# A change to a kernel

A Trainium2 kernel in raw Bass. Each change is traced through the code before it is run; then its result is given, and at the end why.

## The inputs

From the reference program:

~~~python
kernel_name = 'mk_gnn_preln_d4_gnn_r16_a83d61'
~~~

The reference program's inputs, by name, type and shape:

~~~text
x: float32 [3125, 128]
src: int32 [50000]
dst: int32 [50000]
edge_weight: float32 [50000]
L0_gnn_W0: float32 [128, 64]
L0_gnn_b0: float32 [64]
L0_gnn_W1: float32 [128, 64]
L0_gnn_b1: float32 [64]
L0_gnn_fc0: float32 [64, 1]
L0_gnn_bf0: float32 [1]
L0_gnn_fc1: float32 [64, 1]
L0_gnn_bf1: float32 [1]
L1_gnn_W_lin: float32 [128, 128]
L1_gnn_b_lin: float32 [128]
L1_gnn_W_att: float32 [256, 4]
L1_gnn_b_att: float32 [4]
L2_gnn_Wq1: float32 [128, 512]
L2_gnn_bq1: float32 [512]
L2_gnn_Wk1: float32 [128, 512]
L2_gnn_bk1: float32 [512]
L2_gnn_Wv1: float32 [128, 512]
L2_gnn_bv1: float32 [512]
L2_gnn_Ws1: float32 [128, 512]
L2_gnn_bs1: float32 [512]
L2_gnn_Wq2: float32 [512, 256]
L2_gnn_bq2: float32 [256]
L2_gnn_Wk2: float32 [512, 256]
L2_gnn_bk2: float32 [256]
L2_gnn_Wv2: float32 [512, 256]
L2_gnn_bv2: float32 [256]
L2_gnn_Ws2: float32 [512, 128]
L2_gnn_bs2: float32 [128]
L3_gnn_ln_gamma: float32 [128]
L3_gnn_ln_beta: float32 [128]
L3_gnn_W: float32 [128, 256]
L3_gnn_b: float32 [128]
~~~

## The kernel

This version passes the check below. Parts that the changes do not touch are left out, as marked.

~~~python
import concourse.bass as bass
from concourse import mybir
from contextlib import ExitStack
class Steps:
    def __init__(self, eng, sem, i, per, first=0):
        self.eng, self.sem, self.start, self.per, self.n = eng, sem, i * per + first, per, 0
    def did(self, ins):
        self.n += 1
        ins.then_inc(self.sem, 1)
    def link(self, ins):
        self.did(ins)
        self.eng.wait_ge(self.sem, self.start + self.n)
    def end(self):
        assert self.n == self.per, (self.n, self.per)
def gnn_stack(nc, a, out):
    f32, bf16, i32 = mybir.dt.float32, mybir.dt.bfloat16, mybir.dt.int32
    ALU, ACT, AX = mybir.AluOpType, mybir.ActivationFunctionType, mybir.AxisListType.X
    ds = bass.ds
    x_in, src_in, dst_in, w_in = a["x"], a["src"], a["dst"], a["edge_weight"]
    P, F = 128, 128
    N, E = x_in.shape[0], src_in.shape[0]
    NB = -(-N // P)
    NFULL = N // P
    NREST = N - NFULL * P
    NP = NB * P
    J = 400
    HU = 8
# ... lines 28 to 31 left out
    S4 = 4
    U = S4 * HU
    G = -(-(E // P + NB) // U)
    T = G * U
    TQ = T // 4
    TP = T + 1 + (P * J - E) // P
    CB = 5
    CH = NB // CB
    CN = CB * P
    BIG = float(2.0 ** 120)
# ... lines 42 to 52 stand in the diff
    WN = 32
# ... lines 54 to 59 left out
    with ctx:
        def sb(name, shape, dt=f32):
            return ctx.enter_context(nc.sbuf_tensor(name, shape, dt))
        def sem(name):
            return ctx.enter_context(nc.semaphore(name))
        def dram(name, shape, dt=f32):
            return nc.dram_tensor(name, shape, dt, kind="Internal").ap()
        RW = (3, 2)
        rec_dram = [dram("rec_by_src", [P * TP, RW[0]]), dram("rec_by_dst", [P * TP, RW[1]])]
        loT_dram = [dram("loT_src", [J, P], bf16), dram("loT_dst", [J, P], bf16)]
# ... lines 70 to 75 stand in the diff
        t_h2 = dram("t_h2", [NP, F])
# ... lines 77 to 81 left out
        acc = sb("acc", [P, NB, 512])
# ... lines 83 to 86 left out
        alpha = sb("alpha", [P, T, 4])
        ident = sb("ident", [P, P])
        iota_f = sb("iota_f", [P, P])
        pidx = sb("pidx", [P, 1])
# ... lines 91 to 94 left out
        def view(base, at, shape, dt=f32):
# ... lines 96 to 107 left out
        def carve(at, shape, dt=f32):
            return view(work, at, shape, dt)
# ... lines 110 to 112 left out
        ring140 = carve(0, [U, 140])
# ... lines 114 to 118 left out
        l0_small = carve(9920, [6, 32])
        relB = carve(10240, [2, HU * P], bf16)
# ... lines 121 to 133 left out
        assert (NB - 1) * 4 * PER + PER <= STRIP
# ... lines 135 to 145 stand in the diff
        base_lo = carve(10496, [2, HU * 25], bf16)
# ... lines 147 to 169 left out
        relF = bigf[:, t0 + 4 * T:t0 + 5 * T]
# ... lines 171 to 173 left out
        relTs = view(bigf, o1, [4, P], bf16)
        dloTs = view(bigf, o1 + 256, [4, P], bf16)
# ... lines 176 to 198 left out
        node_pos = sb("node_pos", [P, NB], i32)
        deg = [sb("degree_out", [P, NB]), sb("degree_in", [P, NB])]
# ... lines 201 to 215 left out
        XR = 4 * P
# ... lines 217 to 221 left out
        tot = view(accf, 3076, [4, XR])
        pw = view(accf, 5124, [4, XR])
        run = view(accf, 7172, [4, XR])
        keyR = accf[:, 9220:9220 + XR]
# ... lines 226 to 228 left out
        shown = carve(0, [XR, 8])
# ... lines 230 to 232 left out
        hT = carve(1920, [CN])
# ... lines 234 to 239 left out
        ps = ctx.enter_context(nc.psum_tensor("ps", [P, 8, 512], f32))
        psf = ps[:, :, :].rearrange("p a b -> p (a b)")
# ... lines 242 to 244 left out
        records_sum = ps[:, 7, 0:T]
# ... lines 246 to 252 stand in the diff
        tmN = sb("tmN", [P, NB])
        rest = view(accf, 12000, [NB, 4])
# ... lines 255 to 258 left out
        q2 = bigf[:, 0:2 * NP].rearrange("p (b f) -> p b f", f=256)
# ... lines 260 to 266 stand in the diff
        ws2 = carve(9600, [4, 128])
# ... lines 268 to 278 left out
        bv_part = carve(6528, [512], bf16)
# ... lines 280 to 291 left out
        bv4 = view(h2T, 2688, [4, 128])[0:12]
# ... lines 293 to 299 stand in the diff
        qk_b = sb("qk_b", [P, 4])
# ... lines 301 to 304 left out
        bf_b = sb("bf_b", [P, 2])
# ... lines 306 to 308 left out
        s_w0 = sem("weights0_loaded")
        s_pad = sem("pads_set")
        s_filled = sem("rec_dram_filled")
        s_sc = [sem(f"scattered{k}") for k in range(NS)]
        s_cp = sem("scatter_slots_filled")
        s_scd = sem("scatter_order_done")
        s_gate = sem("gate")
        s_rec = sem("rec_back")
        s_relf = sem("rel_compact")
        s_relp = sem("rel_transposed")
        s_rele = sem("rel_evac")
        s_relw = sem("rel_written")
# ... lines 321 to 323 left out
        s_dloB = s_rows[2:4]
        s_gath = [sem(f"gathered{k}") for k in range(S4)]
        s_out = sem("out_written")
        s_wt = sem("weights_loaded")
        s_wT = sem("weights_transposed")
        s_wTe = sem("weights_transposed_copied")
        NWT = 38
# ... lines 331 to 340 left out
        def ph(name):
            if name not in made:
# ... lines 343 to 349 stand in the diff
        RING = {"L1C": 0, "L2A": HALVES, "L2C": 2 * HALVES, "L2D": 3 * HALVES + XH, "L2F": 4 * HALVES + XH}
        CLOSED = {"L0h1": 1, "L0h2": 2, "L1C": 3, "L2F": 4, "L3": 5}
        KEPT = {"v1": 1, "L0h1": 2, "L1C": 3, "L2C": 4}
        SCORED = {"L1": 1, "L2A": 2, "L2D": 3}
        BANKS = [range(b, min(b + 4, NB)) for b in range(0, NB, 4)]
        NBK = len(BANKS)
        TURNED = {"n0": 0, "n1": CH + 1, "n2": CH + NBK + 2, "n3": 2 * CH + NBK + 3, "n4": 3 * CH + NBK + 4}
# ... lines 357 to 368 left out
        SENT = [[NG // NS - (h == NS - 1), GROUPS_BY_DST // NS + (h < GROUPS_BY_DST % NS)] for h in range(NS)]
        VALUES = [sum(SENT[g]) * HU * 16 + CB * 16 for g in range(NS)]
# ... lines 371 to 383 left out
        def half_no(i, h):
            return i * S4 + h
# ... lines 386 to 408 left out
        def loaded_blocks(engine, o, i, h):
            return [b for c in (0, QU) for b in nc.values_load_multi_w_load_instructions(
                blk[o][0:1, ds(i * U + h * HU + c, QU)], engines=[engine], min_val=0, max_val=NB - 1,
                skip_runtime_bounds_check_because="the sort counts block ends and takes the minimum with NB - 1")[1]]
        def tiles_of(i, h):
            return ds(i * U + h * HU, HU)
        def each_half(eng, half):
            with eng.Fori(0, G) as i:
                for h in range(S4):
                    half(i, h)
# ... lines 419 to 424 left out
        def ahead(eng, first, then):
            first(0, 0)
            with eng.Fori(0, G - 1) as i:
                for h in range(S4):
                    first(*((i, h + 1) if h < S4 - 1 else (i + 1, 0)))
                    then(i, h)
            for h in range(S4):
                if h < S4 - 1:
                    first(G - 1, h + 1)
# ... lines 434 to 439 stand in the diff
            for to, edges, loaded in ((kI, src_in, ph("sources_loaded")), (oI, dst_in, s_key), (wF, w_in, s_key)):
                sp.dma_start(to[:, 0:JM], edges[0:P * JM].rearrange("(p j) -> p j", j=JM)).then_inc(loaded, 16)
                sp.dma_start(to[0:EP, JM:JE], edges[P * JM:E].rearrange("(p j) -> p j", j=HU)).then_inc(loaded, 16)
# ... lines 443 to 492 left out
            def records_back(o):
                sp.wait_ge(s_scd, o + 1)
# ... lines 495 to 532 stand in the diff
                sp.wait_ge(ph("node_filled"), FILLED["n2"] + i + 1)
# ... lines 534 to 633 left out
        def _(pool):
# ... lines 635 to 649 left out
            def gate(s, n):
                pool.wait_ge(s, n)
                pool.sem_inc(s_gate, 1)
            def scatter(o):
# ... lines 654 to 668 left out
                def group(i, h, nxt, free):
                    gate(s_cp, (o * (NG - 1) + i * NS + h) * 2 + 2)
                    send(h, range(0, QU))
                    if nxt:
                        slots(*nxt, free)
                    send(h, range(QU, HU))
                last = max(SENT[h][o] for h in range(NS)) - 1
                final = sum(SENT[h][o] > last for h in range(NS))
# ... lines 677 to 683 stand in the diff
                    group(last, h, (last, h + 1) if h < final - 1 else None, True)
# ... lines 685 to 690 stand in the diff
                    pool.sem_inc(ph("ring_free"), S4)
                def slots(i, h, again):
                    if again:
                        pool.wait_ge(s_gath[h], (r * G + i) * HU * 16)
                        pool.sem_inc(s_gate, 1)
                    nc.gpsimd.tensor_copy(idx_slot[:, h * HU:(h + 1) * HU],
                                          rec[o][:, tiles_of(i, h), 0].bitcast(i32)).then_inc(ph("indices"), 1)
                def fetch(h, ks):
                    for k in ks:
                        to = kv_slots(h)[:, k, :] if name == "L2D" else landing[:, h * HU + k, 0:width]
                        nc.gpsimd.indirect_dma_start(
                            to, None, table,
                            bass.IndirectOffsetOnAxis(ap=idx_slot[:, h * HU + k:h * HU + k + 1], axis=0)).then_inc(s_gath[h], 16)
                def half(i, h, nxt, again):
                    gate(ph("indices"), r * G * S4 + half_no(i, h) + 1)
                    if name in RING:
                        gate(ph("ring_free"), RING[name] + half_no(i, h) + 1)
                        if name == "L2A" and not (isinstance(i, int) and i == 0):
                            gate(s_rows[h], copied(i - 1, h))
                        if name == "L2D" and not (isinstance(i, int) and i == 0):
                            gate(s_rows[h], values_copied(i - 1, h))
                        if name == "L2D" and isinstance(i, int) and i == 0 and h >= 2:
                            gate(ph("n2b_evac"), NB + 2 + (h - 1) * HU)
                    elif not (isinstance(i, int) and i == 0):
                        gate(sig(name, "_product"), nth(name, i, h) + 1)
                    fetch(h, range(0, QU))
                    if nxt:
                        slots(*nxt, again)
                    fetch(h, range(QU, HU))
                slots(0, 0, r > 0)
                for stored, n in ready:
                    gate(stored, n)
                for h in range(S4):
                    half(0, h, (0, h + 1) if h < S4 - 1 else (1, 0), r > 0 or h == S4 - 1)
                with pool.Fori(1, G - 1) as i:
                    for h in range(S4):
                        half(i, h, (i, h + 1) if h < S4 - 1 else (i + 1, 0), True)
                for h in range(S4):
                    half(G - 1, h, (G - 1, h + 1) if h < S4 - 1 else None, True)
# ... lines 730 to 736 left out
            for b in range(NB):
                nc.gpsimd.indirect_dma_start(
# ... lines 739 to 745 stand in the diff
            gate(ph("extra_numbers"), 1)
            gate(ph("tile_cols_kept"), 1)
            for to, c in ((picks, 0), (passed, 1)):
                for q in range(4):
                    nc.gpsimd.tensor_scalar(to[0:TQ, q, :], extra_no[0:TQ, :], tile_cols[0:TQ, c, q:q + 1], None, ALU.is_ge).then_inc(ph("extra_numbers"), 1)
# ... lines 751 to 801 left out
        def _(dve):
# ... lines 803 to 805 left out
            def bc(v, n):
                return v.unsqueeze(len(v.shape)).to_broadcast(list(v.shape) + [n])
# ... lines 808 to 1021 left out
                dve.sem_inc(ph("rel_ready"), 1)
# ... lines 1023 to 1027 left out
            dve.sem_inc(ph("node_turned"), 1)
# ... lines 1029 to 1040 left out
            dve.sem_inc(ph("dlo_ready"), 1)
# ... lines 1042 to 1049 stand in the diff
            link(V.tensor_copy(acc[:, :, 64:F], psum_blocks[:, :, 64:F]))
            link(V.tensor_copy(acc[:, :, 128], weights_sum))
            dve.sem_inc(ph("kept"), 1)
            link(V.tensor_copy(acc[:, :, 0:64], psum_blocks[:, :, 0:64]))
            dve.sem_inc(ph("kept"), 1)
# ... lines 1055 to 1067 left out
                dve.sem_inc(ph("l0e_sum"), 1)
# ... lines 1069 to 1080 left out
            def statistics(stage, wait=None):
# ... lines 1082 to 1091 left out
                dve.wait_ge(ph("node_root"), ROOTS["statistics"] + VARS[stage] + 1)
# ... lines 1093 to 1110 stand in the diff
            link(V.tensor_tensor(att_rows[:, 0:4], att_rows[:, 0:4], battb[:, :], ALU.add))
            scores_of = ps[:, 7, 0:NB * 8].rearrange("p (b f) -> p b f", f=8)
            for n, bank in enumerate(BANKS):
                part = slice(bank[0], bank[-1] + 1)
                dve.wait_ge(ph("node_mm"), MM["n1"] + n + 1)
                link(V.tensor_tensor(xl[:, part, :], psum_blocks[:, part, :], rows3[:, 3:4, :].to_broadcast([P, len(bank), F]), ALU.add))
            link(V.tensor_tensor(node1[:, :, 0:4], scores_of[:, :, 0:4],
# ... lines 1118 to 1132 stand in the diff
                return V.tensor_scalar(dst, relB[:, h % 2, :], pidx[:, 0:1], None, ALU.is_equal)
            def scores_first(i, h):
# ... lines 1135 to 1145 stand in the diff
                s = h % 2
# ... lines 1147 to 1162 stand in the diff
                keyI, endI = (accf[:, 3940 + 432 * n:3940 + 432 * n + T].bitcast(i32) for n in range(2))
# ... lines 1164 to 1221 left out
            def softmax(n, H, show):
                R = TQ
                keep, brk, lead, notlead, trail, nottrail = masks(n)
                (CONT, _, A1, B1, AN, BN, CNN, RUN, CR, DR) = (rows[0:H, k, :] for k in range(2, 12))
                dve.sem_inc(ph("sm_scores"), 1)
# ... lines 1227 to 1234 stand in the diff
                mf, ml = ps[0:H, 5, 3 * P:3 * P + R], ps[0:H, 5, 2 * P:2 * P + R]
# ... lines 1236 to 1264 left out
                def merge(h):
                    link(V.scalar_tensor_tensor(tot[0:R, h, :], lead, ps[0:R, 6, h:h + 1], tot[0:R, h, :], ALU.mult, ALU.add))
                    link(V.scalar_tensor_tensor(tot[0:R, h, :], trail, ps[0:R, 6, 8 + h:9 + h], tot[0:R, h, :], ALU.mult, ALU.add))
# ... lines 1268 to 1274 stand in the diff
                    if h:
                        inverse(h - 1)
                inverse(H - 1)
# ... lines 1278 to 1286 stand in the diff
                V.tensor_reduce(v, ps[:, 7, 0:HU * 12].rearrange("p (k c f) -> p k f c", c=3, f=4), AX,
                                ALU.add).then_inc(ph(name + "_read"), 1)
                dve.wait_ge(ph(name + "_read"), half_no(i, h) + 2)
# ... lines 1290 to 1296 left out
            def messages(i, h):
# ... lines 1298 to 1306 left out
                dve.wait_ge(ph("L1C_exp"), half_no(i, h) + 1)
                s.link(V.tensor_tensor(z, pE[:, h % 2, :, 0:4], g[:, :, 136:140], ALU.mult))
                m = g[:, :, 0:F].rearrange("p k (h c) -> p k h c", h=4)
# ... lines 1310 to 1316 stand in the diff
            ahead(dve, messages_first, messages)
            dve.wait_ge(ph("closed"), CLOSED["L1C"])
            link(V.tensor_tensor(x[:, :, :], x[:, :, :], psum_blocks, ALU.add))
            dve.sem_inc(ph("kept"), 1)
            dve.sem_inc(ph("node_turned"), 1)
# ... lines 1322 to 1351 left out
                    V.tensor_tensor(prod[:, k, :].rearrange("p (h c) -> p h c", h=4), q, g, ALU.mult).then_inc(sig("L2A", "_multiplied"), 1)
# ... lines 1353 to 1361 left out
                V.tensor_tensor(alpha[:, tiles_of(i, h), :], aS[:, sl, :], pl, ALU.add).then_inc(sig("L2A", "_scored"), 1)
# ... lines 1363 to 1435 left out
            dve.sem_inc(ph("kept"), 1)
# ... lines 1437 to 1473 left out
                    V.tensor_tensor(q, q, kv_slots(h)[:, k, 0:256], ALU.mult).then_inc(sig("L2D", "_multiplied"), 1)
# ... lines 1475 to 1481 left out
                V.tensor_copy(alpha[:, tiles_of(i, h), 0:2], aS[:, sl, 0:2]).then_inc(sig("L2D", "_scored"), 1)
# ... lines 1483 to 1503 left out
            dve.sem_inc(ph("sums_zero"), 1)
# ... lines 1505 to 1524 left out
            dve.sem_inc(ph("node_turned"), 1)
# ... lines 1526 to 1546 left out
            dve.sem_inc(ph("sums_zero"), 1)
            sweep_one_hots("L3", 1, False)
            dve.wait_ge(ph("closed"), CLOSED["L3"])
            dve.sem_inc(ph("node_turned"), 1)
# ... lines 1551 to 1559 left out
        def _(act):
# ... lines 1561 to 1581 left out
            with act.Fori(0, CH) as i:
# ... lines 1583 to 1586 left out
                A.activation(hT, psf[:, 0:CN], ACT.Copy).then_inc(ph("node_hT"), 1)
                act.wait_ge(ph("node_mm"), MM["n0"] + i + 2)
                act.wait_ge(ph("node_stored"), STORED["n0"] + i + 1)
                A.activation(vs.rearrange("p b f -> p (b f)"), psf[:, 1024:1024 + CN], ACT.Copy).then_inc(ph("n0_evac"), 1)
            act.wait_ge(ph("keyT_written"), 16)
# ... lines 1592 to 1605 stand in the diff
            A.activation(wkT[:, :, 0:F], ps[:, 6, :].rearrange("p (h f) -> p h f", h=4), ACT.Copy)
            A.activation(bq1T[:, :], bq1T[:, :], ACT.Copy, scale=ROOTD)
            A.activation(wlinT, ps[:, 5, 256:384], ACT.Copy)
            A.activation(w3T[:, :, :].rearrange("p a b -> p (a b)"), ps[:, 5, 0:256], ACT.Copy).then_inc(s_wTe, 1)
# ... lines 1610 to 1615 left out
            A.activation(qk_rows[:, 0:3, :].rearrange("p h f -> p (h f)"), ps[:, 5, 0:387], ACT.Copy)
# ... lines 1617 to 1622 stand in the diff
                act.wait_ge(ph("node_stats"), VARS[stage] * 2 + 2)
            def norm(stage, i, to, what, x_):
                for b in range(i * CB, (i + 1) * CB):
                    A.activation(to[:, b, :], x_[:, b, :], what, bias=shift[:, b:b + 1], scale=inv[:, b:b + 1]).then_inc(ph("node_normed"), 1)
# ... lines 1627 to 1639 left out
            def softmax(n, H, show, factor=1.0):
                if n == 1:
                    act.wait_ge(ph("tile_tables"), 2)
                    A.activation(tile_cols[0:TQ, :, :].rearrange("p c q -> p (c q)"), ps[0:TQ, 4, 0:12], ACT.Copy).then_inc(ph("tile_cols_kept"), 1)
                for h in range(H):
                    act.wait_ge(ph("sm_steps"), sm_step(n, "shifted", h))
# ... lines 1646 to 1652 stand in the diff
                        A.activation(alpha[:, :, h].rearrange("p (r q) -> p q r", q=4),
                                     ps[:, h, 0:T].rearrange("p (q r) -> p q r", q=4), ACT.Copy, scale=factor).then_inc(ph("sm_back"), 1)
                        if n == 1:
                            act.wait_ge(ph("sm_returned"), sm_turned_back(n, h, True))
# ... lines 1657 to 1664 stand in the diff
# ... lines 1665 to 1688 left out
            act.sem_inc(sig("L2A", "_scored"), 2)
# ... lines 1690 to 1750 left out
        def _(pe):
# ... lines 1752 to 1817 left out
            def sweep_sums(name, o, width, degrees=False):
                product = sig(name, "_product")
                credit(pe, name, "_product", S4)
                open_sums(7)
                def half(i, h):
                    blocks = loaded_blocks(mybir.EngineType.PE, o, i, h)
                    pe.wait_ge(sig(name, "_onehot"), nth(name, i, h) + 1)
                    pe.wait_ge(s_gath[h], gathered(name, i))
                    for k in range(HU):
                        b = blocks[k]
                        s = h * HU + k
                        if degrees:
                            M.matmul(weights_sum[:, ds(b, 1)], oh[:, s, :], one_column[:, :], start=False, stop=False)
                        ins = M.matmul(psum_blocks[:, ds(b, 1), 0:width], oh[:, s, :], ring[:, h * HU + k, 0:width].unsqueeze(1),
                                       start=False, stop=False)
                    ins.then_inc(product, 1)
                    if PER_HALF.get(name, 0) and not (isinstance(i, int) and i == 0):
                        add_records(name, i, h)
                if name == FIRST_MOVING:
                    pe.sem_inc(ph("records_added"), MOST)
                    M.matmul(records_sum, zero_b[:, 0:P], zero_b[:, 0:T], start=True, stop=False)
                (but_first if PER_HALF.get(name, 0) else each_half)(pe, half)
                if name == "L0h2":
                    M.matmul(records_sum[:, 0:1], zero_b[:, 0:P], zero_b[:, 0:1], start=False, stop=True)
                close_sums(7).then_inc(ph("closed"), 1)
# ... lines 1843 to 1870 left out
            def rel_transpose(v, bank):
                for q in range(4):
# ... lines 1873 to 1901 stand in the diff
                M.transpose(ps[:, 6, h * P:(h + 1) * P], wk1[:, h * P:(h + 1) * P], ident[:, :])
            for h in range(2):
                M.transpose(ps[:, 5, h * P:(h + 1) * P], w3[:, h * P:(h + 1) * P], ident[:, :])
            M.transpose(ps[:, 5, 256:384], wlin[:, :], ident[:, :]).then_inc(s_wT, 1)
# ... lines 1906 to 1912 left out
# ... lines 1913 to 1918 stand in the diff
                    last = M.transpose(psum_blocks[:, b, :], h_all[:, b, :], ident[:, :])
                last.then_inc(ph("node_turned"), 1)
            for n, bank in enumerate(BANKS):
                pe.wait_ge(ph("node_hT"), HT["n1"] + n + 1)
# ... lines 1923 to 1928 left out
            pe.sem_inc(ph("L1_picked"), 2)
# ... lines 1930 to 1949 stand in the diff
                    last = M.transpose(ps[0:TQ, 4, q * P:(q + 1) * P], keyS.rearrange("p (r q) -> p r q", q=4)[:, :, q], ident[:, :])
                last.then_inc(ph("sm_keys_turned"), 1)
                if n == 1:
                    M.matmul(ps[:, 6, 0:T], ident[:, 0:1].to_broadcast([P, P]), keyS, start=True, stop=True).then_inc(ph("tile_tables"), 1)
# ... lines 1954 to 1956 left out
            def softmax(n, H, show):
# ... lines 1958 to 1984 left out
                if not show:
                    for h in range(H):
# ... lines 1987 to 1990 left out
                        if n == 1:
                            if h >= 2:
                                pe.wait_ge(ph("extras_back"), h - 1)
# ... lines 1994 to 2000 stand in the diff
                pe.wait_ge(ph(name + "_read"), half_no(i, h) + 1)
                table = node12[:, :, :, :].rearrange("p b c f -> p b (c f)")
# ... lines 2003 to 2006 left out
            def blocks_of(o, i, h):
# ... lines 2008 to 2014 stand in the diff
# ... lines 2015 to 2018 left out
            def sums_c(i, h):
                m = half_no(i, h)
                blocks = blocks_of(1, i, h)
# ... lines 2022 to 2052 left out
            pe.sem_inc(sig("L2A", "_looked"), 2)
            pe.sem_inc(ph("L2A_summed"), HU)
            pe.sem_inc(sig("L2A", "_multiplied"), HU)
            pe.sem_inc(sig("L2A", "_reduced"), HU)
# ... lines 2057 to 2134 left out
                pe.sem_inc(sig("L2D", "_looked"), 1)
# ... lines 2136 to 2211 left out
~~~

## The check

Each version is built for the chip and then run in the instruction-level simulator with its race detector on. The run must end, and the outputs must be finite and agree with the reference within bounds. A version can fail by a data race, a semaphore race, a deadlock, NaN or inf, wrong values, a read of memory that it has not written, or a refusal by the build. The simulator fills memory that was never written with NaN and refuses most reads of bytes that still belong to an earlier tile. The race detector takes semaphore waits and drains, with what follows from them, as order. Queue order serves between TensorE's matmuls and transposes, except in the row-tile case below; on another engine it does not order a compute instruction's write after an earlier compute instruction's read, whatever the distance. It also counts as data races, when nothing orders them, two engines on one PSUM bank and 32-partition quadrant, reads included; two matmuls from different row tiles of one tiling mode into one bank and quadrant; and two Pool instructions in which different Q7 cores both read or both write the same 16 partitions, the cores being counted from each operand's start partition. A wait on an engine's compute instruction covers its earlier compute instructions. Most reads of SBUF or PSUM bytes last written under another tensor's name are refused, padding included.

## Change 1, to the kernel above

~~~diff
--- before.py
+++ after.py
@@ -42,11 +42,12 @@
     NG = J // HU
     NS = 5
     JQ = J // 4
-    PER_HALF = {"L0h1": 2, "L0h2": 4}
+    PER_HALF = {"L0h1": 1, "L0h2": 3}
     MOST = max(PER_HALF.values())
     MOVED = (G - 1) * 4 * sum(PER_HALF.values())
     MOVED_FROM = {"L0h1": 0, "L0h2": (G - 1) * 4 * PER_HALF["L0h1"]}
     GROUPS_BY_DST = (JE - MOVED) // HU
+    OWN_BEFORE_LAST = 1
     FIRST_MOVING = "L0h1" if PER_HALF["L0h1"] else "L0h2"
     FIRST_MOVED = JE - MOVED
     assert FIRST_MOVED == GROUPS_BY_DST * HU
@@ -70,6 +71,8 @@
         relT_dram = [dram("relT_by_src", [T, P], bf16), dram("relT_by_dst", [T, P], bf16)]
         dloT_dram = dram("dloT_by_src", [T, P], bf16)
         pos_dram = dram("softmax_by_position", [T * P, 8])
+        own_dram = dram("own_scores_by_position", [T * P + 1, 4])
+        t_own = dram("own_scores", [NP, 4])
         t_v0 = dram("t_v0", [NP, F])
         t_v1 = dram("t_v1", [NP, 65])
         t_xl = dram("t_xl", [NP, 140])
@@ -135,11 +138,11 @@
         prod = view(accf, 3076, [HU, 512])
         ohv = carve(8192, [2 * HU, P])
         zero_f = carve(10752, [512], bf16)
-        ohTr = carve(0, [2, HU * P], bf16)
+        own = carve(6528, [512, 4])
         ohTd = carve(2048, [2, HU * P], bf16)
-        dloB = carve(4096, [2, HU * P], bf16)
-        ohhi1 = carve(5120, [2, HU * 26])
-        pick1 = carve(5568, [HU * 104])
+        dloB = relB
+        ohhi1 = carve(5120, [2, HU * NB])
+        pick1 = carve(5568, [HU * 4 * NB])
         looked = sb("looked", [P, 2, HU * 4])
         relw = sb("relw", [P, 2, HU, 5])
         base_hi = carve(10240, [2, HU * 25], bf16)
@@ -246,7 +249,9 @@
         psum_blocks = psf[:, 0:NP].rearrange("p (b f) -> p b f", f=P)
         node1 = sb("node1", [P, NB, 16])
         node12 = sb("node12", [P, NB, 3, 4], bf16)
-        node11 = sb("node11", [P, NB, 3, 4], bf16)
+        by_block12 = sb("by_block12", [P, 3, 4, NB], bf16)
+        own_pos = sb("own_pos", [P, NB], i32)
+        first_key = sb("first_key", [P, 1], i32)
         sums = sb("sums", [P, NB, 4])
         tile_no = sb("tile_no", [P, 4])
         tile_cols = sb("tile_cols", [P, 3, 4])
@@ -260,7 +265,7 @@
         s2 = bigf[:, 2 * NP:3 * NP].rearrange("p (b f) -> p b f", f=F)
         kv = [bigf[:, at:at + CB * 512].rearrange("p (b f) -> p b f", f=512) for at in (3 * NP, 2 * NP)]
         hT_all = accf[:, NP:2 * NP]
-        wlinT = carve(5120, [P])
+        wlinT = carve(10752, [P])
         OVERWRITTEN = 2 * HU
         flT = carve(5120, [2, CN], bf16)
         wkv2 = carve(7552, [4, 512])
@@ -293,7 +298,7 @@
         bv12 = sb("bv12", [12, 4, 128], bf16)
         third = sb("third", [12, 4])
         w3 = h2T[:, 1440:1696]
-        wqT = carve(4608, [4, P])
+        wqT = carve(10240, [4, P])
         wkT = view(h2T, 1696, [4, 129])
         qk_w = wq1
         wq2 = [view(wq1, 0, [2, 256]), view(qk_rows[:, :, :].rearrange("p h f -> p (h f)"), 0, [2, 256])]
@@ -343,7 +348,7 @@
                 made[name] = sem(name)
             return made[name]
         rounds = {n: r for r, n in enumerate(("L0h1", "L0h2", "L1C", "L2A", "L2D", "L3"))}
-        rel_rounds = {n: r for r, n in enumerate(("L1", "L1C", "L2A", "L2D"))}
+        rel_rounds = {n: r for r, n in enumerate(("L1C", "L2A", "L2D"))}
         EARLIER = {"L0h2": 1, "L3": 2, "L2D": 1}
         SHARED = {"L0h1": "sum", "L0h2": "sum", "L3": "sum", "L2A": "dot", "L2D": "dot"}
         HALVES = G * S4
@@ -434,6 +439,8 @@
                 then(G - 1, h)
         def bases_of(i, s):
             return before_tile[:, :, ds(i * 2 * HU + s * HU, HU)].rearrange("p b k -> p k b")
+        def found_scores(s):
+            return psf[:, s * 1024:(s + 1) * 1024].rearrange("p (k z) -> p k z", z=P)
         @block.sync
         def _(sp):
             sp.wait_ge(s_pad, 1)
@@ -495,38 +502,49 @@
                 sp.dma_start(rec[o][:, :, :].rearrange("p t w -> p (t w)"),
                              rec_dram[o].rearrange("(p t) w -> p (t w)", p=P)[:, 0:T * RW[o]]).then_inc(s_rec, 16)
             def rel_rows_out(o):
-                sp.wait_ge(s_rele, 2 if o == 0 else 3)
-                sp.dma_start(relT_dram[o].rearrange("(q r) e -> r q e", q=4), relTs[0:TQ, :, :]).then_inc(s_relw, 16)
-                if o == 0:
-                    sp.dma_start(dloT_dram.rearrange("(q r) e -> r q e", q=4), dloTs[0:TQ, :, :]).then_inc(s_relw, 16)
+                sp.wait_ge(s_rele, o + 1)
+                to, rows_T = (relT_dram[1], relTs) if o else (dloT_dram, dloTs)
+                sp.dma_start(to.rearrange("(q r) e -> r q e", q=4), rows_T[0:TQ, :, :]).then_inc(s_relw, 16)
             def rel_rows(name, o):
                 used = ph("rel_used")
-                if name == "L1":
-                    sp.sem_inc(used, 2)
+                sp.sem_inc(used, 2)
                 with sp.Fori(0, G) as i:
                     for h in range(S4):
                         sp.wait_ge(used, rel_rounds[name] * G * S4 + half_no(i, h) + 1)
                         rows_h = relT_dram[o][tiles_of(i, h), :].rearrange("t e -> (t e)")
                         sp.dma_start(relB[:, h % 2, :], rows_h.partition_broadcast(P)).then_inc(s_relB[h % 2], 16)
-                        if name == "L1":
-                            dlo_h = dloT_dram[tiles_of(i, h), :].rearrange("t e -> (t e)")
-                            sp.dma_start(dloB[:, h % 2, :], dlo_h.partition_broadcast(P)).then_inc(s_dloB[h % 2], 16)
+            def target_rows(i, h, used):
+                if used:
+                    sp.wait_ge(ph("L1_onehot"), half_no(i, h) - 1)
+                dlo_h = dloT_dram[tiles_of(i, h), :].rearrange("t e -> (t e)")
+                sp.dma_start(dloB[:, h % 2, :], dlo_h.partition_broadcast(P)).then_inc(s_dloB[h % 2], 16)
             records_back(0)
             rel_rows_out(0)
             sp.wait_ge(ph("kept"), KEPT["v1"])
             sp.dma_start(t_v1.rearrange("(b p) f -> p b f", p=P), acc[:, :, 64:129]).then_inc(ph("v1_table"), 16)
+            sp.dma_start(own_dram[0:T * P, :].rearrange("(p a x) f -> p a (x f)", p=P, a=T // 32),
+                         acc[:, 0:T // 32, 384:512]).then_inc(ph("own_filled"), 16)
+            sp.wait_ge(s_relw, 16)
+            for h in (0, 1):
+                target_rows(0, h, False)
             sp.wait_ge(ph("n1_done"), 1)
+            sp.dma_start(t_own.rearrange("(b p) f -> p b f", p=P), node1[:, :, 0:4]).then_inc(ph("xl_table"), 16)
             sp.dma_start(t_xl.rearrange("(b p) f -> p b f", p=P)[:, :, 0:F], xl).then_inc(ph("xl_table"), 16)
-            sp.wait_ge(s_relw, 32)
-            rel_rows("L1", 0)
+            for h in (2, 3):
+                target_rows(0, h, True)
+            with sp.Fori(1, G) as i:
+                for h in range(S4):
+                    target_rows(i, h, True)
+            sp.wait_ge(ph("own_sent"), 16 * (NB + 1))
+            sp.dma_start(own[0:TQ, 1:XR, :], own_dram[0:T * P, :].rearrange("(r x) f -> r x f", x=XR)[:, 1:XR, :]).then_inc(ph("own_back"), 16)
             records_back(1)
             sp.wait_ge(ph("scored"), SCORED["L1"])
             sp.dma_start(pos_dram.rearrange("(r x) f -> r (x f)", x=XR), shown[0:TQ, :, :].rearrange("p x f -> p (x f)")).then_inc(ph("pos_written"), 16)
             rel_rows_out(1)
             for g in range(NS):
-                sp.wait_ge(s_sc[g], VALUES[g])
+                sp.wait_ge(ph("sums_inverted"), g + 1)
                 sp.dma_start(table_rows(t_xl, g)[:, :, F:F + 12], node1[:, g * CB:(g + 1) * CB, 0:12]).then_inc(ph("xl_table"), 16)
-            sp.wait_ge(s_relw, 48)
+            sp.wait_ge(s_relw, 32)
             rel_rows("L1C", 1)
             sp.wait_ge(ph("kept"), KEPT["L1C"])
             for i in range(CH):
@@ -677,7 +695,14 @@
                 slots(0, 0, o == 1)
                 for h in range(NS):
                     group(0, h, (0, h + 1) if h < NS - 1 else (1, 0), o == 1 or h == NS - 1)
-                with pool.Fori(1, last) as i:
+                ahead_of_own = max(last - OWN_BEFORE_LAST, 1) if o else last
+                if ahead_of_own > 1:
+                    with pool.Fori(1, ahead_of_own) as i:
+                        for h in range(NS):
+                            group(i, h, (i, h + 1) if h < NS - 1 else (i + 1, 0), True)
+                if o == 1:
+                    own_rows()
+                for i in range(ahead_of_own, last):
                     for h in range(NS):
                         group(i, h, (i, h + 1) if h < NS - 1 else (i + 1, 0), True)
                 for h in range(final):
@@ -685,6 +710,18 @@
                 for h in range(NS):
                     gate(s_sc[h], sum(SENT[h][0:o + 1]) * HU * 16)
                 pool.sem_inc(s_scd, 1)
+            def own_rows():
+                gate(ph("own_filled"), 16)
+                gate(ph("n1_done"), 1)
+                for b in range(NB):
+                    nc.gpsimd.indirect_dma_start(
+                        own_dram, bass.IndirectOffsetOnAxis(ap=own_pos[:, b:b + 1], axis=0),
+                        node1[:, b, 0:4], None).then_inc(ph("own_sent"), 16)
+                gate(ph("xl_table"), 32)
+                gate(ph("n1_done"), 2)
+                nc.gpsimd.indirect_dma_start(
+                    own[:, 0, :], None, t_own,
+                    bass.IndirectOffsetOnAxis(ap=first_key[:, 0:1], axis=0)).then_inc(ph("own_sent"), 16)
             def gathers(name, o, table, width, landing, *ready):
                 r = rounds[name]
                 if name in RING and RING[name] == 0:
@@ -739,7 +776,7 @@
                     node1[:, b, 4:12], None, pos_dram,
                     bass.IndirectOffsetOnAxis(ap=node_pos[:, b:b + 1], axis=0)).then_inc(s_sc[b // CB], 16)
             gate(ph("rel_ready"), 2)
-            gathers("L1C", 1, t_xl, 140, ring140, (ph("xl_table"), 16 + 16 * NS))
+            gathers("L1C", 1, t_xl, 140, ring140, (ph("xl_table"), 32 + 16 * NS))
             gathers("L2A", 1, t_h2, F, ring, (ph("node_rows"), ROWS["n2"] + 16 * CH))
             gate(ph("sm_turned"), 5)
             nc.gpsimd.iota(extra_no, [[1, NX]], base=0, channel_multiplier=0, allow_small_or_imprecise_dtypes=True).then_inc(ph("extra_numbers"), 1)
@@ -1042,8 +1079,25 @@
             link(V.tensor_single_scalar(dI, rec[0][:, :, 0].bitcast(i32), 7, ALU.arith_shift_right))
             link(V.tensor_copy(dhiF, dI))
             dve.wait_ge(ph("node_rows"), ROWS["n0"] + 16 * CH)
-            dve.wait_ge(s_rele, 2)
+            dve.wait_ge(s_rele, 1)
             V.memset(zero_b, 0.0).then_inc(ph("sums_zero"), 1)
+            dve.wait_ge(s_wt, NWT * 16)
+            for n in range(3):
+                link(V.tensor_reduce(third[:, n:n + 1], ident[0:12, 4 * n:4 * n + 4], AX, ALU.add))
+            bv_all, bv_now, bv_out = bv4[:, :, :].rearrange("p h f -> p (h f)"), bv_part[0:12, :], bv12[:, :, :].rearrange("p h f -> p (h f)")
+            for n in range(3):
+                link(V.tensor_copy(bv_now, bv_all))
+                if n < 2:
+                    link(V.tensor_tensor(bv_all, bv_all, bv_now, ALU.subtract))
+                if n == 0:
+                    link(V.tensor_scalar(bv_out, bv_now, third[:, 0:1], None, ALU.mult))
+                else:
+                    link(V.scalar_tensor_tensor(bv_out, bv_now, third[:, n:n + 1], bv_out, ALU.mult, ALU.add))
+            link(V.memset(acc[:, 0:T // 32, 384:512], 0.0))
+            link(V.tensor_copy(l0_small[:, 4, 0:NB], node_pos[:, :]))
+            link(V.tensor_scalar(l0_small[:, 5, 0:NB], deg[0][:, :], 0.0, float(T * P), ALU.is_equal, ALU.mult))
+            link(V.tensor_tensor(own_pos[:, :], l0_small[:, 4, 0:NB], l0_small[:, 5, 0:NB], ALU.max))
+            link(V.memset(first_key[:, :], 0.0))
             moved_edges()
             sweep_one_hots("L0h1", 0, True)
             dve.wait_ge(ph("closed"), CLOSED["L0h1"])
@@ -1093,18 +1147,7 @@
                 link(V.reciprocal(inv, dev))
                 link(V.scalar_tensor_tensor(shift, mean_var[:, :, 0], -1.0, inv, ALU.mult, ALU.mult))
                 dve.sem_inc(ph("node_stats"), 1)
-            dve.wait_ge(s_wt, NWT * 16)
-            for n in range(3):
-                link(V.tensor_reduce(third[:, n:n + 1], ident[0:12, 4 * n:4 * n + 4], AX, ALU.add))
-            bv_all, bv_now, bv_out = bv4[:, :, :].rearrange("p h f -> p (h f)"), bv_part[0:12, :], bv12[:, :, :].rearrange("p h f -> p (h f)")
-            for n in range(3):
-                link(V.tensor_copy(bv_now, bv_all))
-                if n < 2:
-                    link(V.tensor_tensor(bv_all, bv_all, bv_now, ALU.subtract))
-                if n == 0:
-                    link(V.tensor_scalar(bv_out, bv_now, third[:, 0:1], None, ALU.mult))
-                else:
-                    link(V.scalar_tensor_tensor(bv_out, bv_now, third[:, n:n + 1], bv_out, ALU.mult, ALU.add))
+            dve.wait_ge(ph("own_filled"), 16)
             dve.sem_inc(ph("node_turned"), 1)
             statistics("n1")
             dve.wait_ge(s_wTe, 2)
@@ -1118,15 +1161,13 @@
                                  att_rows[:, 0:4].unsqueeze(1).to_broadcast([P, NB, 4]), ALU.add))
             link(V.tensor_tensor(node1[:, :, 12:16], scores_of[:, :, 4:8],
                                  att_rows[:, 4:8].unsqueeze(1).to_broadcast([P, NB, 4]), ALU.add))
-            link(V.memset(ohhi1, 1.0))
             def split(lk_, parts, value):
                 for n in range(3):
                     lk_(V.tensor_copy(parts[n], value))
                     if n < 2:
                         lk_(V.tensor_tensor(value, value, parts[n], ALU.subtract))
-            for table, values in ((node12, node1[:, :, 12:16]), (node11, node1[:, :, 0:4])):
-                link(V.tensor_copy(rest, values))
-                split(link, [table[:, :, c, :] for c in range(3)], rest)
+            link(V.tensor_copy(rest, node1[:, :, 12:16]))
+            split(link, [by_block12[:, c, :, :].rearrange("p f b -> p b f") for c in range(3)], rest)
             dve.sem_inc(ph("n1_done"), 1)
             def rel_one_hots(name, i, h, dst):
                 dve.wait_ge(s_relB[h % 2], rel_count(name, i, h))
@@ -1135,11 +1176,8 @@
                 s = h % 2
                 dve.wait_ge(s_dloB[s], (i * 2 + h // 2 + 1) * 16)
                 dve.wait_ge(ph("L1_found"), half_no(i, h) + 1)
-                V.tensor_scalar(ohTd[:, s, :], dloB[:, s, :], pidx[:, 0:1], None, ALU.is_equal)
-                rel_one_hots("L1", i, h, ohTr[:, s, :]).then_inc(ph("L1_onehot"), 1)
-                dve.wait_ge(ph("L1_onehot"), half_no(i, h) + 1)
-                dve.sem_inc(ph("rel_used"), 1)
-                hi = ohhi1[:, s, :].rearrange("p (k b) -> p k b", b=26)[:, :, 0:NB]
+                V.tensor_scalar(ohTd[:, s, :], dloB[:, s, :], pidx[:, 0:1], None, ALU.is_equal).then_inc(ph("L1_onehot"), 1)
+                hi = ohhi1[:, s, :].rearrange("p (k b) -> p k b", b=NB)
                 V.tensor_tensor(hi, bc(dhiF[:, tiles_of(i, h)], NB),
                                 bval[:, 0:NB].unsqueeze(1).to_broadcast([P, HU, NB]), ALU.is_equal).then_inc(ph("L1_high"), 1)
             def scores_then(i, h):
@@ -1147,16 +1185,14 @@
                 m = half_no(i, h)
                 dve.wait_ge(ph("L1_high"), m + 1)
                 dve.wait_ge(ph("L1_found"), m + 3)
-                two = pick1.rearrange("p (c z f) -> p c z f", c=2, f=4)
-                hi = ohhi1[:, s, :].rearrange("p (c z) -> p c z", c=2)
-                V.tensor_tensor(two, ps[:, 2 * s:2 * s + 2, 0:416].rearrange("p c (z f) -> p c z f", f=4),
-                                bc(hi, 4), ALU.mult).then_inc(ph("L1_picked"), 1)
+                hi = ohhi1[:, s, :].rearrange("p (k b) -> p k b", b=NB)
+                V.tensor_tensor(pick1.rearrange("p (k f b) -> p k f b", f=4, b=NB),
+                                found_scores(s)[:, :, 0:4 * NB].rearrange("p k (f b) -> p k f b", f=4),
+                                hi.unsqueeze(2).to_broadcast([P, HU, 4, NB]), ALU.mult).then_inc(ph("L1_picked"), 1)
                 dve.wait_ge(ph("L1_picked"), m + 3)
-                V.tensor_reduce(alpha[:, tiles_of(i, h), :], pick1.rearrange("p (k b f) -> p k f b", b=26, f=4), AX,
+                V.tensor_reduce(alpha[:, tiles_of(i, h), :], pick1.rearrange("p (k f b) -> p k f b", f=4, b=NB), AX,
                                 ALU.add).then_inc(ph("L1_scored"), 1)
                 dve.wait_ge(ph("L1_scored"), m + 1)
-            ahead(dve, scores_first, scores_then)
-            link(V.scalar_tensor_tensor(alpha[:, :, :], alpha[:, :, :], 0.2, alpha[:, :, :], ALU.mult, ALU.max))
             def windows_of_tiles():
                 first_key = ps[:, 6, 0:T]
                 gap, last = accf[:, 3076:3076 + T], accf[:, 3508:3508 + T]
@@ -1227,8 +1263,15 @@
                 back = slice(None, None, -1)
                 def spread(h):
                     link(V.tensor_tensor_scan(tot[0:R, h, back], brk[:, 1:XR + 1][:, back], run[0:R, h, back], -BIG, ALU.add, ALU.max))
+                if n == 0:
+                    dve.wait_ge(ph("own_back"), 16)
                 for h in range(H):
+                    if n == 0:
+                        link(V.tensor_tensor_scan(pw[0:R, h, :], keep[:, 0:XR], own[0:R, :, h], 0.0, ALU.mult, ALU.add))
                     dve.wait_ge(ph("sm_turned"), (0, 4, 8)[n] + h + 1)
+                    if n == 0:
+                        link(V.tensor_tensor(pw[0:R, h, :], ps[0:R, h, :], pw[0:R, h, :], ALU.add))
+                        link(V.scalar_tensor_tensor(ps[0:R, h, :], pw[0:R, h, :], 0.2, pw[0:R, h, :], ALU.mult, ALU.max))
                     link(V.tensor_tensor_scan(run[0:R, h, :], brk[:, 0:XR], ps[0:R, h, :], -BIG, ALU.add, ALU.max))
                     spread(h)
                 dve.sem_inc(ph("sm_rows"), 1)
@@ -1268,7 +1311,8 @@
                     dve.sem_inc(ph("sm_steps"), 1)
                 def inverse(h):
                     dve.wait_ge(ph("sm_made"), sm_made(n, "safe", h))
-                    link(V.reciprocal(shown[0:R, :, 4 + h] if show else tot[0:R, h, :], tot[0:R, h, :]))
+                    if not show:
+                        link(V.reciprocal(tot[0:R, h, :], tot[0:R, h, :]))
                     dve.sem_inc(ph("sm_steps"), 1)
                 for h in range(H):
                     merge(h)
@@ -1278,9 +1322,17 @@
                 if n == 1:
                     window_tables()
             softmax_keys(0, 0, 4)
+            link(V.tensor_scalar(first_key[0:TQ, :], keyR[0:TQ, 0:1], 0.0, None, ALU.max))
+            dve.sem_inc(ph("n1_done"), 1)
+            ahead(dve, scores_first, scores_then)
             softmax(0, 4, True)
             dve.sem_inc(ph("scored"), 1)
+            link(V.tensor_copy(node12[:, :, :, :].rearrange("p b c f -> p c f b"), by_block12[:, :, :, :]))
             records(1)
+            for g in range(NS):
+                dve.wait_ge(s_sc[g], VALUES[g])
+                sums_of = node1[:, g * CB:(g + 1) * CB, 8:12]
+                V.reciprocal(sums_of, sums_of).then_inc(ph("sums_inverted"), 1)
             def looked_up(name, i, h):
                 v = looked[:, h % 2, :].rearrange("p (k f) -> p k f", f=4)
                 dve.wait_ge(sig(name, "_looked"), half_no(i, h) + 3)
@@ -1310,7 +1362,7 @@
                 s.link(V.tensor_tensor(m, m, bc(z, 32), ALU.mult))
             link(V.memset(zero_b, 0.0))
             dve.sem_inc(ph("sums_zero"), 1)
-            dve.wait_ge(ph("xl_table"), 16 + 16 * NS)
+            dve.wait_ge(ph("xl_table"), 32 + 16 * NS)
             link(V.tensor_scalar(tmN[:, :], deg[1][:, :], 0.0, None, ALU.is_equal))
             link(V.tensor_tensor(xl, xl, bc(tmN[:, :], F), ALU.mult))
             link(V.tensor_tensor(x[:, :, :], x[:, :, :], xl, ALU.add))
@@ -1592,14 +1644,7 @@
             keep_counts(1)
             high_bases(1)
             act.wait_ge(s_relp, 1)
-            A.activation(relTs[0:TQ, :, :].rearrange("p q e -> p (q e)"), ps[0:TQ, 7, :], ACT.Copy).then_inc(s_rele, 1)
-            act.wait_ge(s_relp, 2)
             A.activation(dloTs[0:TQ, :, :].rearrange("p q e -> p (q e)"), ps[0:TQ, 6, :], ACT.Copy).then_inc(s_rele, 1)
-            act.wait_ge(s_w0, 128)
-            for hop in (0, 1):
-                act.wait_ge(ph("l0e_sum"), hop + 1)
-                A.activation(l0_small[:, 4, 0:NB], l0_small[:, 3, 0:NB], ACT.Sigmoid,
-                             bias=bf_b[:, hop:hop + 1]).then_inc(ph("l0e_gate"), 1)
             act.wait_ge(s_wt, NWT * 16)
             act.wait_ge(s_wT, 1)
             A.activation(wqT[:, :, :].rearrange("p h f -> p (h f)"), ps[:, 7, :], ACT.Copy, scale=ROOTD)
@@ -1617,6 +1662,11 @@
             A.activation(watt[:, :], ps[:, 6, 258:266], ACT.Copy)
             A.activation(att_rows[:, :], ps[:, 6, 266:274], ACT.Copy)
             A.activation(qk_rows[:, 3, :], ps[:, 6, 129:258], ACT.Copy).then_inc(s_wTe, 1)
+            act.wait_ge(s_w0, 128)
+            for hop in (0, 1):
+                act.wait_ge(ph("l0e_sum"), hop + 1)
+                A.activation(l0_small[:, 4, 0:NB], l0_small[:, 3, 0:NB], ACT.Sigmoid,
+                             bias=bf_b[:, hop:hop + 1]).then_inc(ph("l0e_gate"), 1)
             def root(stage):
                 act.wait_ge(ph("node_stats"), VARS[stage] * 2 + 1)
                 A.activation(dev, dev, ACT.Sqrt).then_inc(ph("node_root"), 1)
@@ -1646,7 +1696,7 @@
                     A.activation(pw[0:TQ, h, :], pw[0:TQ, h, :], ACT.Exp).then_inc(ph("sm_made"), 1)
                 for h in range(H):
                     act.wait_ge(ph("sm_steps"), sm_step(n, "merged", h))
-                    A.activation(tot[0:TQ, h, :], tot[0:TQ, h, :], ACT.Copy, bias=1e-16).then_inc(ph("sm_made"), 1)
+                    A.activation(shown[0:TQ, :, 4 + h] if show else tot[0:TQ, h, :], tot[0:TQ, h, :], ACT.Copy, bias=1e-16).then_inc(ph("sm_made"), 1)
                 if not show:
                     for h in range(H):
                         act.wait_ge(ph("sm_returned"), sm_turned_back(n, h))
@@ -1657,8 +1707,7 @@
                             A.activation(alpha_x[:, :, h], ps[:, 5 + 2 * (h % 2), 0:NX], ACT.Copy).then_inc(ph("extras_back"), 1)
             softmax_keys(0, 4)
             softmax(0, 4, True)
-            act.wait_ge(s_relp, 3)
-            act.wait_ge(s_relw, 32)
+            act.wait_ge(s_relp, 2)
             A.activation(relTs[0:TQ, :, :].rearrange("p q e -> p (q e)"), ps[0:TQ, 7, :], ACT.Copy).then_inc(s_rele, 1)
             def exp_l1c(i, h):
                 act.wait_ge(ph("L1C_dve"), half_no(i, h) * 5 + 3)
@@ -1873,29 +1922,10 @@
                     last = M.transpose(ps[0:TQ, bank, q * P:(q + 1) * P], v[:, q * TQ:(q + 1) * TQ], ident[:, :])
                 last.then_inc(s_relp, 1)
             pe.wait_ge(ph("map_kept"), 2)
-            pe.wait_ge(ph("rel_ready"), 1)
-            rel_transpose(relF, 7)
             pe.wait_ge(ph("dlo_ready"), 1)
             rel_transpose(dloF, 6)
-            pe.wait_ge(s_rele, 2)
-            pe.wait_ge(ph("sums_zero"), 1)
-            sweep_sums("L0h1", 0, F, True)
-            pe.wait_ge(ph("kept"), KEPT["L0h1"])
-            sweep_sums("L0h2", 0, 65)
-            def by_block(weights, turned=hT):
-                for b in range(CB):
-                    last = M.matmul(psf[:, 1024 + b * P:1024 + (b + 1) * P], turned[:, b * P:(b + 1) * P], weights,
-                                    start=True, stop=True)
-                return last
-            def by_nodes(at, pairs, flags_turned=0):
-                for c, w in ((0, 512), (512, CN - 512)):
-                    for n, (wt, mv) in enumerate(pairs):
-                        if flags_turned and c == 0 and n == 2:
-                            pe.wait_ge(ph("n2b_flT"), flags_turned)
-                        last = M.matmul(psf[:, at + c:at + c + w], wt, mv(c, w), start=n == 0, stop=n == len(pairs) - 1)
-                return last
+            pe.wait_ge(s_rele, 1)
             pe.wait_ge(s_wt, NWT * 16)
-            pe.wait_ge(ph("node_turned"), TURNED["n1"] + 1)
             for h in range(4):
                 M.transpose(ps[:, 7, h * P:(h + 1) * P], wq1[:, h * P:(h + 1) * P], ident[:, :])
             for h in range(4):
@@ -1913,6 +1943,23 @@
             M.matmul(ps[:, 6, 258:266], wlinT, watt[:, :], start=True, stop=True)
             M.matmul(ps[:, 6, 266:274], blinT[:, 0:1].to_broadcast([P, P]), watt[:, :], start=True, stop=True).then_inc(s_wT, 1)
             pe.wait_ge(s_wTe, 2)
+            pe.wait_ge(ph("sums_zero"), 1)
+            sweep_sums("L0h1", 0, F, True)
+            pe.wait_ge(ph("kept"), KEPT["L0h1"])
+            sweep_sums("L0h2", 0, 65)
+            def by_block(weights, turned=hT):
+                for b in range(CB):
+                    last = M.matmul(psf[:, 1024 + b * P:1024 + (b + 1) * P], turned[:, b * P:(b + 1) * P], weights,
+                                    start=True, stop=True)
+                return last
+            def by_nodes(at, pairs, flags_turned=0):
+                for c, w in ((0, 512), (512, CN - 512)):
+                    for n, (wt, mv) in enumerate(pairs):
+                        if flags_turned and c == 0 and n == 2:
+                            pe.wait_ge(ph("n2b_flT"), flags_turned)
+                        last = M.matmul(psf[:, at + c:at + c + w], wt, mv(c, w), start=n == 0, stop=n == len(pairs) - 1)
+                return last
+            pe.wait_ge(ph("node_turned"), TURNED["n1"] + 1)
             for bank in BANKS:
                 pe.wait_ge(ph("node_normed"), NORMED["n1"] + bank[-1] + 1)
                 for b in bank:
@@ -1930,20 +1977,13 @@
             def score(i, h):
                 s = h % 2
                 m = half_no(i, h)
-                blocks = loaded_blocks(mybir.EngineType.PE, 0, i, h)
                 pe.wait_ge(ph("L1_onehot"), m + 1)
                 pe.wait_ge(ph("L1_picked"), m + 1)
                 for k in range(HU):
-                    bank, at = 2 * s + k // 4, (k % 4) * 104
                     for c in range(3):
-                        M.matmul(ps[:, bank, at:at + 100].rearrange("p (b f) -> p b f", f=4), ohTd[:, s, k * P:(k + 1) * P],
-                                 node12[:, :, c, :], start=c == 0, stop=c == 2)
-                    for c in range(3):
-                        last = M.matmul(ps[:, bank, at + 100:at + 104].rearrange("p (b c f) -> p b c f", b=1, c=1), ohTr[:, s, k * P:(k + 1) * P],
-                                        node11[:, ds(blocks[k], 1), c:c + 1, :], start=c == 0, stop=c == 2)
+                        last = M.matmul(found_scores(s)[:, k, 0:4 * NB], ohTd[:, s, k * P:(k + 1) * P],
+                                        by_block12[:, c, :, :].rearrange("p f b -> p (f b)"), start=c == 0, stop=c == 2)
                 last.then_inc(ph("L1_found"), 1)
-            pe.wait_ge(ph("n1_done"), 1)
-            each_half(pe, score)
             def softmax_keys(n, H):
                 pe.wait_ge(ph("sm_keys"), n + 1)
                 for q in range(4):
@@ -1994,7 +2034,9 @@
                             for q in range(4):
                                 last = M.matmul(ps[:, 5 + 2 * (h % 2), 0:NX], pw[0:TQ, h, q * P:(q + 1) * P], picks[0:TQ, q, :], start=q == 0, stop=q == 3)
                             last.then_inc(ph("sm_returned"), 1)
+            pe.wait_ge(ph("n1_done"), 1)
             softmax_keys(0, 4)
+            each_half(pe, score)
             softmax(0, 4, True)
             def look_up(name, i, h, blocks, one_hots):
                 pe.wait_ge(ph("rel_used"), rel_rounds[name] * G * S4 + half_no(i, h) + 3)
@@ -2008,7 +2050,7 @@
                 return loaded_blocks(mybir.EngineType.PE, o, i, h)
             pe.wait_ge(ph("rel_ready"), 2)
             rel_transpose(relF, 7)
-            pe.wait_ge(s_rele, 3)
+            pe.wait_ge(s_rele, 2)
             pe.wait_ge(ph("sums_zero"), 2)
             for what in ("_product", "_looked"):
                 pe.sem_inc(ph("L1C" + what), 2)
~~~

### Trace

1. Hunks in order.
 - `PER_HALF` goes from 2/4 to 1/3, and `OWN_BEFORE_LAST` is new.
 - DRAM tensors `own_dram` and `t_own` are new.
 - `own` is carved at 6528. `dloB` becomes `relB`. `ohhi1` and `pick1` are resized. `wlinT` and `wqT` move to 10752 and 10240.
 - `by_block12`, `own_pos` and `first_key` are new, and `node11` goes.
 - `rel_rounds` loses "L1". `found_scores` spans banks 2s and 2s+1.
 - SP: `rel_rows_out`, `rel_rows`, `target_rows`, the fill of `own_dram` and its way back, and the `sums_inverted` waits.
 - Pool: the scatter loop is split around `own_rows`, and `xl_table` counts become 32+80.
 - DVE: bias splitting moves before L0; L1 uses one one-hot; softmax adds `own`; sums are inverted per node.
 - ACT and PE: weight transposes move before L0, `s_relp`/`s_rele` lose one count, and keys come before scores.

2. Scatter counts. The printed strides suggest NB = 25, G = 13 and T = 416 (`T // 32` = 13). MOVED becomes 12·4·4 = 192, formerly 288. The difference, 96, is twelve groups of 8, so `assert FIRST_MOVED == GROUPS_BY_DST * HU` keeps its divisibility. If JE is 392, there are 25 groups by target, five per lane, so `last` = 4 and `final` = 5. The loop does i = 1, 2, then `own_rows()`, then i = 3, then i = 4 as the final groups. Every `nxt` is the following group, so the count closes. Whether the moved-edge scratch accepts odd counts is decided in lines left out.

3. Work space. `relB` has 2·1024 bf16, so words 10240 to 11264. `wqT` takes 10240 to 10752 and `wlinT` 10752 to 10880. Does the early `target_rows(0, h, False)` destroy them? It follows `kept` 1, which follows the close of L0h1. PE starts L0h1 only after `pe.wait_ge(s_wTe, 2)`, after the printed matmul that reads `wlinT`. That closes for the weights. `base_hi` and `base_lo` also lie there; their late readers are in lines left out.
 `ohhi1` takes 5120 to 5520, `pick1` 5568 to 6368 and `own` 6528 to 8576. They are disjoint. `ohTd` at 2048 lies under `shown`, but `shown` is filled only in softmax, after the scores.

4. L1 target rows. Half 2 waits `L1_onehot` for 1, so half 0 has consumed slot 0. Half 3 waits for 2. The last half, 51, waits for 50, which is half 49. DVE waits `(i * 2 + h // 2 + 1) * 16` on the slot's own semaphore: 16 for halves 0 and 1, 32 for 2 and 3. This closes.
 `found_scores(s)` writes 100 columns of each 128, four groups per bank, each finished before the next `start`. PE waits `L1_picked` for m+1 against a credit of 2, so half m-2 has been read. Keys use bank 4 and scores banks 0 to 3. `ohhi1` slot reuse closes through `dve.wait_ge(ph("L1_scored"), m + 1)`.

5. Own scores. The fill writes 128·13·32 = 53248 rows, which is T·P. `own_rows` gates on `own_filled` and `n1_done` before scattering. The gather of `t_own` waits `xl_table` 32 and `n1_done` 2, after `first_key` is linked. The 26 DMAs make the 16·26 that SP waits for. A second `n1_done` comes after `softmax_keys`, whose PE half needs only the first, so there is no cycle. Nodes of degree zero share the row T·P, which is never read. The Trainium skill, DMA page, warns that one writer's data lands for a repeated index and wants indices unique within one DMA; that the row has no reader settles only which value lands.

6. Softmax. The scan restarts through `keep` and adds `own`. The following `tensor_tensor` has one PSUM input, and the 0.2 maximum writes fp32 to PSUM. Both are legal on VectorE. ACT stores the sums in `shown` and DVE waits `sm_made`. The later `reciprocal` waits `s_sc[g]`, and SP waits `sums_inverted`. This closes.

7. Credits on `rel_used`. Before, `if name == "L1": sp.sem_inc(used, 2)` gave two credits once, and later rounds counted on. Now `sp.sem_inc(used, 2)` stands without a guard at the top of `rel_rows`, while `rel_rounds` still numbers "L1C", "L2A" and "L2D" on one running count. Does a second call follow? The rounds exist for all three names, and `look_up` waits `rel_rounds[name] * G * S4 + half_no(i, h) + 3`. The calls for L2A and L2D would lie in SP lines left out, so this remains conditional on them.

8. The count if they call it. L1C starts with 2; its 52 halves bring 54. A second call makes 56. L2A half 0 waits for 53, half 1 for 54, half 2 for 55 and half 3 for 56, and all pass before DVE has used any L2A row. Half 2 writes `relB[:, 0, :]` over half 0's row while DVE may be reading it. A middle half m likewise passes two halves early, up to half 51.
 On PE, L2A half 0 waits for 52 + 3 = 55, meant to mean that DVE has made its one-hots. The value 56 meets it at once. A second later call gives four surplus credits.

9. Could another wait hide this? The printed SP loop has only `sp.wait_ge(used, ...)` before each `relB` DMA. `s_relB` orders the DMA before its reader, not the reader before the next DMA. Waits before a call can cover the earlier round's tail, but not halves 2 and 3 inside L2A. The threshold arithmetic closes for one call only.

10. Remaining pieces. `rel_rows_out(1)` waits `s_rele` 2, and ACT now increments it twice in all: once for `dloTs`, once for `relTs`. These are different buffers, so dropping ACT's wait on `s_relw` closes. The early use of the weights needs their DMAs issued before L0; that line is left out.

11. Weighing. The L1 and own-score paths close on printed waits, apart from scratch in lines left out. The unguarded credit is the strongest fault: with the later rounds served by `rel_rows`, as its `name` argument and the round table indicate, a relB row and a one-hot are touched with no order. A surplus credit lets instructions run early, so an unordered access should be met before a wrong value. The forecast is a data race, held with moderate confidence because the later calls are not printed.

Verdict before the run: it fails with a data race (chance of passing: 42 in 100).

### Result

The version passed the check.

## Why change 1 passed

A near version failed with a data race:

~~~text
RaceCondition: Single-core race (core 0)
WRITE(acc) without proper synchronization with prior op READ(acc) that updates own_filled to 16, but this WRITE only waited on own_filled >= 0. The prior op is SDMA packets on HWDGE queue of SP (qSPDynamicHW) engines 0,1,2,3,4,5,6,7,8,9,10,11,12,13,14,15 (#166 on engine 0).
Prior Instruction I-203 :  SP DMACopy out=[dt.float32@own_scores_by_position_set:[[128, 1664], [1, 1], [1, 128]]] in=[dt.float32@acc_set+384:[[12800, 128], [512, 13], [1, 128]]] queue=qSPDynamicHW mode=Copy oob_is_err=True cce_op=AluOpType.bypass single_packet=False ant_dge_precooked=False  update:S[own_filled]+=16
[cut]
~~~

From that version to this one:

~~~diff
--- before.py
+++ after.py
@@ -536,5 +536,5 @@
                 for h in range(S4):
                     target_rows(i, h, True)
-            sp.wait_ge(ph("own_sent"), 16 * NB)
+            sp.wait_ge(ph("own_sent"), 16 * (NB + 1))
             sp.dma_start(own[0:TQ, 1:XR, :], own_dram[0:T * P, :].rearrange("(r x) f -> r x f", x=XR)[:, 1:XR, :]).then_inc(ph("own_back"), 16)
             records_back(1)
@@ -722,5 +722,5 @@
                 nc.gpsimd.indirect_dma_start(
                     own[:, 0, :], None, t_own,
-                    bass.IndirectOffsetOnAxis(ap=first_key[:, 0:1], axis=0)).then_inc(ph("own_back"), 16)
+                    bass.IndirectOffsetOnAxis(ap=first_key[:, 0:1], axis=0)).then_inc(ph("own_sent"), 16)
             def gathers(name, o, table, width, landing, *ready):
                 r = rounds[name]
@@ -1148,4 +1148,5 @@
                 link(V.scalar_tensor_tensor(shift, mean_var[:, :, 0], -1.0, inv, ALU.mult, ALU.mult))
                 dve.sem_inc(ph("node_stats"), 1)
+            dve.wait_ge(ph("own_filled"), 16)
             dve.sem_inc(ph("node_turned"), 1)
             statistics("n1")
@@ -1264,5 +1265,5 @@
                     link(V.tensor_tensor_scan(tot[0:R, h, back], brk[:, 1:XR + 1][:, back], run[0:R, h, back], -BIG, ALU.add, ALU.max))
                 if n == 0:
-                    dve.wait_ge(ph("own_back"), 32)
+                    dve.wait_ge(ph("own_back"), 16)
                 for h in range(H):
                     if n == 0:
~~~

The easiest place to break is the borrowed part of `acc`. SP fills `own_dram` from `acc[:, 0:T // 32, 384:512]`, which is 13 blocks reaching up to word 6656 of the row. The n1 stage likely reuses some of those words: `hT_all = accf[:, NP:2 * NP]` covers words 3200 to 6400, though the lines that write it are left out.

`dve.wait_ge(ph("own_filled"), 16)` just before `dve.sem_inc(ph("node_turned"), 1)` keeps it right. It holds DVE's later writes, and through `pe.wait_ge(ph("node_turned"), TURNED["n1"] + 1)` the transposes and what follows from them.

The near version lacks that wait. Its message names I-203, the fill from `acc_set+384` with `[512, 13]`, and a WRITE(acc) that "only waited on own_filled >= 0". The message is cut before the writer; likely it is a write of the n1 stage. The rule comes from the message, and the Trainium skill's DMA page agrees: only the full count of 16 shows that a DMA has finished.

The other lines differing between the versions move the gather's count from `own_back` to `own_sent`. The message does not concern them.

On a chip. No chip run of this version is shown, and a pass in the simulator leaves that open.

The trace in hindsight. The forecast fell at steps 7 and 11; steps 8 and 9 only work out what step 7 supposed. Step 7 quoted `sp.sem_inc(used, 2)` and supposed that L2A and L2D also call `rel_rows`; step 11 turned that condition into the verdict. The arithmetic of step 8 holds, but only for that supposed second call. Printed code pointed the other way: `look_up` waits `rel_rounds[name] * G * S4 + half_no(i, h) + 3`, so L2A half 0 needs 55, exactly 2 + 52 + 1, with the two credits given once for all rounds. With the pass, the passing version evidently does not have this fault.

No step visited the end of the `acc` loan. Step 5 checked `own_filled` only for Pool's scatter and never asked who next writes words 384 to 512 of each block. The added `dve.wait_ge(ph("own_filled"), 16)` was printed and answers it. The near version's race stood in that place.

To carry over. When a change adds a DMA that reads a borrowed strip of a large scratch tensor, find the next writer of that strip through every view and check that it waits for the DMA's full count. A surplus-credit fault needs a printed second call before it can decide a verdict.
